# A change to a kernel

A Trainium2 kernel in raw Bass. Each change is traced through the code before it is run; then its result is given, and at the end why.

## The inputs

From the reference program:

~~~python
kernel_name = 'mk_audio_tower_d1_tok_audfeat768_r4_d629cf'
~~~

The reference program's inputs, by name, type and shape:

~~~text
x: float32 [64, 375, 192]
L0_tok_w: float32 [192, 192]
L0_attn_w_qkv: float32 [576, 192]
L0_attn_b_qkv: float32 [576]
L0_attn_w_proj: float32 [192, 192]
L0_attn_b_proj: float32 [192]
L0_attn_sw_qkv: float32 [576]
L0_attn_sw_proj: float32 [192]
L0_attn_s_a1: float32 [1]
L0_attn_s_attn: float32 [1]
L0_attn_s_a2: float32 [1]
L0_attn_s_a3: float32 [1]
L0_ffn_scale: float32 [192]
L0_ffn_gate_w: float32 [16, 192]
L0_ffn_gate_b: float32 [16]
L0_ffn_w1: float32 [16, 192, 384]
L0_ffn_b1: float32 [16, 384]
L0_ffn_w2: float32 [16, 192, 192]
L0_ffn_b2: float32 [16, 192]
~~~

## The kernel

This version passes the check below. Parts that the changes do not touch are left out, as marked.

~~~python
from contextlib import ExitStack
import concourse.bass as bass
import numpy as np
from concourse import mybir
BATCH, SEQ, C = 64, 375, 192
TOK = (SEQ - 2) // 2 + 1
REST = TOK - 128
BLOCKS = BATCH // 2
HEADS, DH = 12, 16
EXPERTS, TOPK = 16, 4
PAD = 64 - REST
REST_ROWS = ((0, REST), (64 + PAD, 128))
COLS = 384
SLOT_COL = (0, 256, 128)
KEY_COL = (0, 192 + PAD)
TILES = EXPERTS * 3 // 2
STEPS = 24
RING, LRING = 6, 3
GROUPS, GH = 3, 4
UNITS = 3 * GH
UW = TOK
SHARE = UNITS // 2
GW = UNITS * UW
W1COLS = TILES * 256 + EXPERTS
WSCALE = 64.0
MAGIC = 1.5 * 2.0**23
HMAGIC = 1536.0
BIG = 3.0e38
LIMIT, ALPHA = 7.0, 1.702
GLU_MAX = LIMIT / (1.0 + float(np.exp(-ALPHA * LIMIT)))
EPS = 1e-5
LOOP_FROM, LOOP_TO = 4, 30
LAST_BODY = BLOCKS + 2
def build(nc, a):
# ... lines 35 to 37 left out
    with ctx:
        def sb(name, shape, d):
            return ctx.enter_context(nc.sbuf_tensor(name, shape, d))
        class Signal:
            def __init__(self, name, per=1):
                self.sem, self.per = ctx.enter_context(nc.semaphore(name)), per
            def at(self, b, i=0):
                v = b * self.per + (i + 1)
                return (prep.sem, 1) if isinstance(v, int) and v <= 0 else (self.sem, v)
        def plain(eng):
            eng.sem_inc(taken.sem, 1)
        id16 = sb("id16", [128, 128], f16)
# ... lines 50 to 111 left out
        cstats = sb("cstats", [128, 3, 8], f32)
        cmv = sb("cmv", [128, 3, 2], f32)
        cvar = sb("cvar", [128, 4], f32)
        crstd = sb("crstd", [128, 4], f32)
        cvar2 = sb("cvar2", [128, 4], f32)
        crstd2 = sb("crstd2", [128, 4], f32)
        res = [sb(f"res{i}", [128, 3, C], f32) for i in range(2)]
# ... lines 119 to 129 left out
        gsr = sb("gsr", [128, 4], f32)
        gw = sb("gw", [128, 3, 48], f32)
        gh16 = sb("gh16", [128, 3, EXPERTS], f16)
        wT32 = [sb(f"wT32{i}", [48, COLS], f32) for i in range(2)]
        wT16 = [w[0:32, 0:COLS // 2].bitcast(f16) for w in wT32]
# ... lines 135 to 143 left out
        bank = [ctx.enter_context(nc.psum_tensor(f"bank{i}", [128, 512], f32)) for i in range(8)]
# ... lines 145 to 158 left out
        a_difT = Signal("a_difT", 2)
        a_sc_ps = Signal("a_sc_ps", 2)
        a_tanh = Signal("a_tanh", 2)
        a_dve = Signal("a_dve", 6)
        a_rstd = Signal("a_rstd")
        a_split = Signal("a_split", 2)
        a_xT_ps = Signal("a_xT_ps", 2)
        a_xT = Signal("a_xT", 2)
        a_qk_ps = Signal("a_qk_ps", 6)
        a_qk_lin = Signal("a_qk_lin", 6)
        a_qk_rnd = Signal("a_qk_rnd", 6)
        a_qk = Signal("a_qk", 6)
        a_v_ps = Signal("a_v_ps", 2)
        a_v_act = Signal("a_v_act", 2)
        a_v_dve = Signal("a_v_dve", 5)
        b_sc_ps = Signal("b_sc_ps", 24)
        b_y = Signal("b_y", 24)
        b_dve = Signal("b_dve", 3 * 18)
        b_sq = Signal("b_sq", 3)
        b_t4 = Signal("b_t4", 3)
        b_t4_act = Signal("b_t4_act", 3)
        b_sub = Signal("b_sub", 3)
        v_pt_ps = Signal("v_pt_ps", 12)
        v_pt = Signal("v_pt", 12)
        v_av_ps = Signal("v_av_ps", 12)
        v_lin = Signal("v_lin", 3)
        v_rnd = Signal("v_rnd", 3)
        v_o = Signal("v_o", 3)
        c_proj_ps = Signal("c_proj_ps", 2)
        c_proj = Signal("c_proj", 2)
        c_gate = Signal("c_gate")
        c_dve = Signal("c_dve", 40)
        c_rstd = Signal("c_rstd", 2)
        c_tT_ps = Signal("c_tT_ps", 2)
        c_tT = Signal("c_tT", 3)
        c_gate_ps = Signal("c_gate_ps")
        c_tanh = Signal("c_tanh")
        c_wT_ps = Signal("c_wT_ps")
        c_wT = Signal("c_wT", 2)
        d_g_ps = Signal("d_g_ps", TILES)
        d_l_ps = Signal("d_l_ps", TILES)
        d_w_ps = Signal("d_w_ps", TILES)
        d_u = Signal("d_u", TILES)
        d_v = Signal("d_v", TILES)
        d_w = Signal("d_w", TILES)
        d_p = Signal("d_p", TILES)
        d_act = Signal("d_act", TILES)
        d_y_ps = Signal("d_y_ps", TILES)
        d_sum = Signal("d_sum", 2)
        d_out = Signal("d_out")
        KAPPA, KX, NINVX, Q1OFF, CLAMP, HB, CP, KO, KP3, S3C = range(10)
        def cc(i):
            return consts[:, i:i + 1]
        def runs_a(k):
            return not isinstance(k, int) or 0 <= k + 1 < BLOCKS
        def runs(b):
            return not isinstance(b, int) or 0 <= b < BLOCKS
        def slot_cols(t2d, s):
            return t2d[:, SLOT_COL[s]:SLOT_COL[s] + 128]
        A_HD, A_H, A_STAT, A_AGG, A_VAR, A_XN = range(6)
        (B_CLIP, B_MAX, B_MCLIP, B_NEG, B_SUB, B_CLAMP, B_Q1, B_XQ, B_P2, B_R, B_E, B_S, B_S4, B_RS4, B_F4, B_T6,
         B_MASK, B_PAT) = range(18)
        NB = 18
        (C_SCALE, C_BIAS, C_RND, C_CLIP, C_H2, C_STAT, C_AGG, C_VAR, C_V1, C_V2, C_XN, C_T, C_HI, C_LO,
         C_RES, C_TOP, C_REP, C_MR, C_MASK, C_D, C_NUM, C_DEN, C_RCP, C_E1, C_E2, C_SUM, C_SR, C_W,
         C_H16, C_HI32, C_LO32) = range(31)
        NC_ = 40
        def b_steps(k, t):
            g, s = t // 8 - 1, t % 8
            b = k
            if g < 0:
                b, g = k - 1, GROUPS - 1
            return [(b, g, s)] if runs(b) else []
        def v_steps(k, t):
            if t < 0:
                return []
            b, g, i = {0: (k - 1, 1, t), 1: (k - 1, 2, t - 8), 2: (k, 0, t - 16)}[t // 8]
            return [(b, g, i)] if i < GH and runs(b) else []
        PREP_DONE = 44
        block = ctx.enter_context(nc.Block())
        def bodies(eng, body):
            for k in range(-1, LOOP_FROM):
                body(k, k % 2)
            with eng.Fori(0, (LOOP_TO - LOOP_FROM) // 2) as turn:
                body(turn * 2 + LOOP_FROM, 0)
                body(turn * 2 + (LOOP_FROM + 1), 1)
            for k in range(LOOP_TO, LAST_BODY + 1):
                body(k, k % 2)
        N_CONST = 19
        @block.sync
        def _(sp):
            for dst, src in [
                (id16[:], a["id16"]), (id32[:], a["id32"]), (sel[:], a["sel"]),
                (tokw[:, 0, :], a["tokw"][0:128, :]), (tokw[0:64, 1, :], a["tokw"][128:192, :]),
                (scal[:], a["scal"].to_broadcast([128, 4])),
                (qscale[:], a["sw_col"]), (qbias[:], a["b_col"]),
                (ee[:].rearrange("p u n -> p (u n)")[:, 0:1920].rearrange("p (t f) -> p t f", t=2), a["wqk"]),
                (flat16[0][:].bitcast(f32)[:, 0:960], a["sw_row"].to_broadcast([128, 960])),
# ... lines 257 to 264 left out
            def load_x(b):
                sp.wait_ge(*a_dve.at(b - 1, A_H))
                for i in range(2):
                    row = a["x"][b * 2 + i, :]
                    sp.dma_start(x[:, i, :], row[0:128 * 2 * C].rearrange("(n f) -> n f", f=2 * C)
                                 ).then_inc(x_loaded.sem, 16)
                    sp.dma_start(x[REST_ROWS[i][0]:REST_ROWS[i][1], 2, :],
                                 row[128 * 2 * C:TOK * 2 * C].rearrange("(n f) -> n f", f=2 * C)
                                 ).then_inc(x_loaded.sem, 16)
            def store(b):
                sp.wait_ge(*d_out.at(b))
                for i in range(2):
                    sp.dma_start(a["out"][b * 2 + i, 0:128, :], yo[:, i, :]).then_inc(stored.sem, 16)
                    sp.dma_start(a["out"][b * 2 + i, 128:TOK, :], yo[REST_ROWS[i][0]:REST_ROWS[i][1], 2, :]
                                 ).then_inc(stored.sem, 16)
            sp.wait_ge(prep.sem, 1)
            load_x(0)
            def body(k, par):
                if isinstance(k, int) and k == 0:
                    sp.wait_ge(prep.sem, PREP_DONE)
                    for c in range(9):
                        if c:
                            sp.wait_ge(w_ready.sem, c)
                        n = 768 if c < 8 else EXPERTS
                        sp.dma_start(wst[:, :, 0:n], a["w1"][:, :, 768 * c:768 * c + n]).then_inc(w_loaded.sem, 16)
                        for r in (64, 96):
# ... lines 291 to 297 left out
        def misc_jobs(k, t):
            jobs = []
            if runs(k + 1):
                A = {0: ("difT0", a_difT, 0), 1: ("difT1", a_difT, 1), 3: ("sc0", a_tanh, 0), 4: ("sc1", a_tanh, 1),
# ... lines 302 to 316 left out
        def _(pe):
            mm = nc.tensor.matmul
            last_reader = [None]
            def claim_w(k):
                if last_reader[0] is not None:
                    sig, off, i = last_reader[0]
                    pe.wait_ge(*sig.at(k + off, i))
            def misc(k, par, name, b, bpar):
                if name in ("difT0", "difT1"):
                    if name == "difT0":
                        pe.wait_ge(*a_dif.at(b))
                    for s in range(3):
                        c0, n = (0, 128) if name == "difT0" else (128, 64)
                        out = slot_cols(B_W[0:n, 0:COLS], s)
                        last = nc.tensor.transpose(out, dif[:, s, c0:c0 + n], id32[:])
                    last.then_inc(a_difT_ps.sem, 1)
                elif name in ("sc0", "sc1"):
                    pe.wait_ge(*a_difT.at(b, 1))
                    for s in ((0, 1) if name == "sc0" else (2,)):
                        o = B_W[:, 192 * (s % 2):192 * (s % 2) + 192]
                        mm(o, slot_cols(dT[:, 0, :], s), tokw[:, 0, :], start=True, stop=False)
                        last = mm(o, slot_cols(dT[0:64, 1, :], s), tokw[0:64, 1, :], start=False, stop=True)
                    last.then_inc(a_sc_ps.sem, 1)
                elif name in ("xT0", "xT1", "tT0", "tT1"):
                    A = name[0] == "x"
                    pe.wait_ge(*(a_split.at(b, 1) if A else c_dve.at(b, C_LO)))
                    ps = B_W[:].bitcast(f16)
                    for s in range(3):
                        if name[2] == "0":
                            nc.tensor.transpose(slot_cols(ps[:, 0:COLS], s), split[:, s, 0:128], id16[:])
                            last = nc.tensor.transpose(slot_cols(ps[:, COLS:2 * COLS], s), lo_main[:, s, :], id16[:])
                        else:
                            last = nc.tensor.transpose(slot_cols(ps[:, 0:COLS], s), split[:, s, 128:256], id16[:])
                    last.then_inc((a_xT_ps if A else c_tT_ps).sem, 1)
                elif name[:2] == "qk":
                    i = int(name[2])
# ... lines 353 to 357 left out
                elif name in ("v0", "v1"):
                    for s in ((0, 1) if name == "v0" else (2,)):
                        o = B_W[:, 192 * (s % 2):192 * (s % 2) + 192]
                        for j in range(3):
                            last = mm(o, slot_cols(xT[:, j, :], s), wqk[:, j // 2, 768:960], start=j == 0, stop=j == 2)
                    last.then_inc(a_v_ps.sem, 1)
                elif name in ("pr0", "pr1"):
                    pe.wait_ge(*v_o.at(b, 2))
                    for s in ((0, 1) if name == "pr0" else (2,)):
                        o = B_W[:, 192 * (s % 2):192 * (s % 2) + 192]
                        for j in range(GROUPS):
# ... lines 369 to 379 left out
                elif name == "wT":
                    pe.wait_ge(*c_dve.at(b, C_LO32))
                    plain(pe)
                    for s in range(3):
                        last = nc.tensor.transpose(slot_cols(B_W[0:48, 0:COLS], s), gw[:, s, :], id32[:])
                    last.then_inc(c_wT_ps.sem, 1)
            def body(k, par):
                d, dp = k - 2, par
                for t in range(STEPS):
                    on_d = runs(d)
                    if on_d:
# ... lines 391 to 395 left out
                        T = tT[dp]
                        c0 = 768 * (t // 3) + 128 * (t % 3)
                        def products(ps, col):
                            for n, (j, w) in enumerate([(0, w1h0), (1, w1h0), (2, w1hR), (0, w1l0), (3, w1l5)]):
                                last = mm(ps[:, 0:COLS], w[:, col:col + 128], T[:, j, :], start=n == 0, stop=n == 4)
                            return last
                        pe.wait_ge(*d_u.at(d, t - 1))
                        products(B_G, c0).then_inc(d_g_ps.sem, 1)
                    for name, b, sig, i in misc_jobs(k, t):
                        claim_w(k)
                        if name == "difT1":
                            plain(pe)
                        off = 1 if name in ("difT0", "difT1", "sc0", "sc1", "xT0", "xT1", "qk0", "qk1", "qk2", "qk3") else (
                            0 if name in ("v0", "v1", "qk4", "qk5") else -1)
                        misc(k, par, name, b, (par + off) % 2)
                        last_reader[0] = (sig, off, i)
                    if on_d:
                        pe.wait_ge(*d_v.at(d, t - 1))
                        products(B_L, c0 + 384).then_inc(d_l_ps.sem, 1)
                    b3, t3 = (d, t - 3) if t >= 3 else (d - 1, t + 21)
                    if runs(b3):
                        if t3 == 0:
                            pe.wait_ge(*d_sum.at(b3 - 1, 1))
                            for s in range(3):
                                o = (B_Y0, B_Y1)[s // 2][:, 192 * (s % 2):192 * (s % 2) + 192]
                                mm(o, slot_cols(wT32[b3 % 2 if isinstance(b3, int) else dp][32:48, :], s), b2[32:48, :],
                                   start=s != 1, stop=False, skip_group_check=True)
                        pe.wait_ge(*d_act.at(b3, t3))
# ... lines 424 to 433 left out
                    if runs(k):
                        h = t // 2
                        r0 = 32 * (h % 4)
                        Q, K = qT[par][r0:r0 + DH, h // 4, :], kT[par][r0:r0 + DH, h // 4, :]
                        pe.wait_ge(*a_qk.at(k, 2 * (h // 4) + 1))
                        pe.wait_ge(*b_y.at(k, t - 1))
                        if t % 2 == 0:
                            for b in range(2):
                                last = mm(B_SC[:, UW * b:UW * b + UW], Q[:, 256 * b:256 * b + 128],
                                          K[:, KEY_COL[b]:KEY_COL[b] + UW], start=True, stop=True)
                        else:
                            for b in range(2):
                                last = mm(B_SC[64 * b:64 * b + 64, 0:UW], Q[:, 128 + 64 * b:192 + 64 * b],
                                          K[:, KEY_COL[b]:KEY_COL[b] + UW], start=True, stop=True)
                        last.then_inc(b_sc_ps.sem, 1)
                    for bv, g, i in v_steps(k, t - 1):
                        vp = (par + (0 if t > 15 else 1)) % 2
                        V = vt[vp]
                        P = pt[i % 2][:].bitcast(bf16)
# ... lines 453 to 491 left out
        def _(sc):
            S = nc.scalar
            def body(k, par):
                d, dp = k - 2, par
                for t in range(STEPS):
# ... lines 497 to 507 left out
                    for name, b, _, _ in misc_jobs(k, t):
# ... lines 509 to 538 left out
                        elif name in ("v0", "v1", "pr0", "pr1"):
                            i = int(name[-1])
                            if name[0] == "v":
                                sc.wait_ge(*a_v_ps.at(b, i))
                                sc.wait_ge(*c_dve.at(b - 2, C_LO))
                            else:
                                sc.wait_ge(*c_proj_ps.at(b, i))
                                if runs(k):
                                    sc.wait_ge(*a_v_dve.at(k, 4))
                            n = 2 - i
                            S.copy(pf[:, 2 * i:2 * i + n, :], B_W[:, 0:192 * n].rearrange("p (s c) -> p s c", s=n)
                                   ).then_inc((a_v_act if name[0] == "v" else c_proj).sem, 1)
                        elif name == "gate":
                            sc.wait_ge(*c_gate_ps.at(b))
# ... lines 553 to 575 left out
                    if runs(k):
# ... lines 577 to 582 left out
                        if t % 2 == 0:
                            S.activation(yb[:, i:i + 2, :], B_SC[:, 0:2 * UW].rearrange("p (u n) -> p u n", u=2),
                                         ACT.Identity, scale=cc(KAPPA), bias=hmagic[:]).then_inc(b_y.sem, 1)
                        else:
                            S.activation(yb[:, i + 2, :], B_SC[:, 0:UW], ACT.Identity, scale=cc(KAPPA), bias=hmagic[:]
                                         ).then_inc(b_y.sem, 1)
# ... lines 589 to 592 left out
                    for bv, g, i in v_steps(k, t - 1):
                        if i == 3:
                            sc.wait_ge(*v_av_ps.at(bv, 4 * g + 3))
                            sc.wait_ge(*v_rnd.at(bv, g - 1))
                            S.activation(of[:], B_AV[:, 0:COLS], ACT.Identity, scale=cc(KO), bias=magic[:]
                                         ).then_inc(v_lin.sem, 1)
                    for b, g, s in b_steps(k, t):
                        if s == 1:
                            sc.wait_ge(*b_dve.at(b, NB * g + B_NEG))
                            sc16 = ai[(g + (par if t >= 8 else par + 1)) % 2]
                            for i in range(UNITS - SHARE, UNITS):
                                last = S.activation(sc16[:, i, :], sc16[:, i, :], ACT.Identity, bias=nmax[:, i:i + 1])
# ... lines 605 to 613 left out
                    if t == 3 and runs(k - 1):
                        sc.wait_ge(*a_dve.at(k - 1, A_H))
                        sc.wait_ge(*c_dve.at(k - 2, C_H2))
                        S.copy(hres[:], h1[(par + 1) % 2][:]).then_inc(a_keep.sem, 1)
                    if t == 22 and runs(k - 1):
# ... lines 619 to 622 left out
            def with_weights(k, par):
                if isinstance(k, int) and k == 0:
                    for c in range(9):
                        n = 768 if c < 8 else EXPERTS
                        sc.wait_ge(w_high.sem, c + 1)
                        S.copy(w1h0[:, 768 * c:768 * c + n], wtmp[0][:, 0:n])
                        S.copy(w1hR[:, 768 * c:768 * c + n], wtmp[1][:, 0:n]).then_inc(prep_act.sem, 1)
                    sc.wait_ge(w_ready.sem, 9)
                body(k, par)
            bodies(sc, with_weights)
        @block.gpsimd
        def _(pool):
            G = nc.gpsimd
            def tile(b, t, par):
                pool.wait_ge(*d_p.at(b, t))
                G.tensor_tensor(u[t % RING][:], u[t % RING][:], lin[t % LRING][:], ALU.mult).then_inc(d_act.sem, 1)
            def body(k, par):
                for t in range(STEPS):
                    if t == 0 and runs(k - 3):
                        tile(k - 3, TILES - 1, par)
                    if t >= 1 and runs(k - 2):
                        tile(k - 2, t - 1, par)
                    if t == 0 and runs(k + 1):
                        if not (isinstance(k, int)):
                            pool.wait_ge(x_loaded.sem, (k + 2) * 64)
                        else:
                            pool.wait_ge(x_loaded.sem, min((k + 2) * 64, 64 * BLOCKS))
                        xb = x
                        pool.wait_ge(*a_dve.at(k, A_HD))
                        pool.wait_ge(*a_difT_ps.at(k, 1))
                        G.tensor_tensor(dif[:], xb[:, :, 0:C], xb[:, :, C:2 * C], ALU.subtract).then_inc(a_dif.sem, 1)
                    if t == 4 and runs(k - 3):
                        pool.wait_ge(*d_sum.at(k - 3, 1))
                        G.tensor_tensor(yo[:], yo[:], res[(par + 1) % 2][:], ALU.add).then_inc(d_out.sem, 1)
                    if t == 7 and runs(k + 1):
                        pool.wait_ge(*a_dve.at(k + 1, A_VAR))
                        pool.wait_ge(*a_dve.at(k, A_XN))
                        G.tensor_tensor(rstd[:, 0:3], vare[:, 0:3], negh[:, 0:3], ALU.pow).then_inc(a_rstd.sem, 1)
                    if t == 16 and runs(k - 1):
                        pool.wait_ge(*c_dve.at(k - 1, C_VAR))
                        G.tensor_tensor(crstd[:, 0:3], cvar[:, 0:3], negh[:, 0:3], ALU.pow).then_inc(c_rstd.sem, 1)
                        pool.wait_ge(*c_dve.at(k - 1, C_V2))
                        G.tensor_tensor(crstd2[:, 0:3], cvar2[:, 0:3], negh[:, 0:3], ALU.pow).then_inc(c_rstd.sem, 1)
                    for b, g, s in b_steps(k, t):
                        if s == 5:
                            pool.wait_ge(*b_dve.at(b, NB * g + B_RS4))
                            plain(pool)
                            for i in range(UNITS - SHARE):
                                last = G.tensor_scalar(ee[:, i, :], ee[:, i, :], rs4[:, i:i + 1], 1.0, ALU.mult, ALU.mult)
                            last.then_inc(b_t4.sem, 1)
            pool.wait_ge(prep.sem, PREP_DONE)
            bodies(pool, body)
        @block.vector
        def _(ve):
            V = nc.vector
            n_prep = [0]
            def step(ins):
                n_prep[0] += 1
                ins.then_inc(prep.sem, 1)
                ve.wait_ge(prep.sem, n_prep[0])
            for tl in (x, *h1, dT, xT, qT[0], qT[1], kT[0], kT[1], vt[0], vt[1], pat, tT[0], tT[1],
                       res[0], res[1], hres, gs, vare, rstd, cvar, crstd, cvar2, crstd2):
                V.memset(tl[:], 0.0)
            step(V.memset(magic[:], MAGIC))
            for tl in (tT[0], tT[1]):
                V.memset(tl[64:65, 3, :], 1.0)
                V.memset(tl[96:97, 3, :], 1.0)
            V.memset(g20[:], BIG)
            V.memset(rep8[:], BIG)
            V.memset(hmagic[:], HMAGIC)
            V.memset(lift[:], (LIMIT - 1.0) * WSCALE)
            step(V.memset(negh[:], -0.5))
            ve.wait_ge(ld_const.sem, 16 * N_CONST)
            step(V.reciprocal(iscal[:], scal[:]))
# ... lines 697 to 699 left out
            def ts(out, in0, sc1, sc2, op0, op1=ALU.bypass):
                if op1 == ALU.bypass:
                    return V.tensor_scalar(out, in0, sc1, None, op0)
                return V.tensor_scalar(out, in0, sc1, sc2, op0, op1)
            def floor(out, src):
                step(ts(tmq, src, MAGIC, MAGIC, ALU.add, ALU.subtract))
                step(V.tensor_tensor(tmr, tmq, src, ALU.is_gt))
                step(V.tensor_tensor(out, tmq, tmr, ALU.subtract))
            step(ts(tmp, s1, s1, 0.25, ALU.mult, ALU.mult))
            step(V.tensor_tensor(cc(KAPPA), tmp, ia, ALU.mult))
# ... lines 710 to 714 left out
            step(ts(cc(NINVX), tmp, -1.0, None, ALU.mult))
            step(ts(cc(Q1OFF), tmp, 0.5, HMAGIC - 0.5, ALU.mult, ALU.add))
            step(ts(tmp, ia, 0.96963238 / 0.35815147, None, ALU.mult))
            floor(bf_, tmp)
# ... lines 719 to 721 left out
            step(V.tensor_tensor(tmp, cc(HB), cc(HB), ALU.mult))
            step(V.tensor_tensor(cc(CP), cf, tmp, ALU.subtract))
            step(ts(tmp, cf, 1.0, 2.0**47, ALU.min, ALU.mult))
            step(ts(cc(KO), tmp, s1, i2, ALU.mult, ALU.mult))
# ... lines 726 to 735 left out
            for t_ in range(2):
                step(V.tensor_tensor(yw[:, t_, :], yw[:, t_, :], ys, ALU.mult))
            step(ts(yw, yw, MAGIC, MAGIC, ALU.add, ALU.subtract))
            step(ts(wqk[:], yw, 127.0, -128.0, ALU.min, ALU.max))
            ew = flat16[1][:].bitcast(f32)[:, 0:576].rearrange("p (t f) -> p t f", t=3)
            for t_ in range(3):
                step(V.tensor_tensor(ew[:, t_, :], ew[:, t_, :], pr, ALU.mult))
            step(ts(ew, ew, MAGIC, MAGIC, ALU.add, ALU.subtract))
            step(ts(wp[:], ew, 127.0, -128.0, ALU.min, ALU.max))
            step(V.memset(bst[64:128, :], 0.0))
            assert n_prep[0] == PREP_DONE, n_prep[0]
            def norm(b, src, stt, agg, base_sig, i_stat, i_agg):
                for s in range(3):
                    last = V.bn_stats(stt[:, s, 0:6], src[:, s, :])
                last.then_inc(base_sig.sem, 1)
                ve.wait_ge(*base_sig.at(b, i_stat))
                plain(ve)
                for s in range(3):
                    last = V.bn_aggr(agg[:, s, :], stt[:, s, 0:6])
                last.then_inc(base_sig.sem, 1)
                ve.wait_ge(*base_sig.at(b, i_agg))
            def stage_a_pool(b, par, hp):
                ve.wait_ge(*a_tanh.at(b, 1))
                V.scalar_tensor_tensor(th[:], th[:], 1.0, dif[:], ALU.add, ALU.mult).then_inc(a_dve.sem, 1)
                ve.wait_ge(*a_dve.at(b, A_HD))
                ve.wait_ge(*a_keep.at(b - 2))
                V.scalar_tensor_tensor(h1[hp][:], th[:], 0.5, x[:, :, C:2 * C], ALU.mult, ALU.add
                                       ).then_inc(a_dve.sem, 1)
                ve.wait_ge(*a_dve.at(b, A_H))
                norm(b, h1[hp], stats, mv, a_dve, A_STAT, A_AGG)
                ts(vare[:, 0:3], mv[:, :, 1], EPS, None, ALU.add).then_inc(a_dve.sem, 1)
            def stage_a_split(b, hp):
                ve.wait_ge(*a_rstd.at(b))
                ve.wait_ge(*c_tT_ps.at(b - 3, 1))
                for s in range(3):
                    last = ts(xn[:, s, :], h1[hp][:, s, :], mv[:, s, 0:1], rstd[:, s:s + 1], ALU.subtract, ALU.mult)
                last.then_inc(a_dve.sem, 1)
                ve.wait_ge(*a_dve.at(b, A_XN))
                V.tensor_copy(hi, xn[:]).then_inc(a_split.sem, 1)
                ve.wait_ge(*a_split.at(b, 0))
                V.tensor_tensor(lo_rest, xn[:, :, 128:C], hi[:, :, 128:C], ALU.subtract)
                V.tensor_tensor(lo_main, xn[:, :, 0:128], hi[:, :, 0:128], ALU.subtract).then_inc(a_split.sem, 1)
            def round_qk(b, par, i):
                dst = (qT, kT)[i % 2][par][:, i // 2, :]
                ve.wait_ge(*a_qk.at(b, i - 1))
                ve.wait_ge(*a_qk_lin.at(b, i))
                ts(qr[:], qf[:], MAGIC, MAGIC, ALU.add, ALU.subtract).then_inc(a_qk_rnd.sem, 1)
                ve.wait_ge(*a_qk_rnd.at(b, i))
                if i < 2:
                    ve.wait_ge(*b_sc_ps.at(b - 2, 23))
                ts(dst, qr[:], 127.0, -128.0, ALU.min, ALU.max).then_inc(a_qk.sem, 1)
            def values(b, par):
                ve.wait_ge(*a_v_act.at(b, 1))
                ve.wait_ge(*v_av_ps.at(b - 2, 11))
                def row(j):
                    return vrow[:, j, :].unsqueeze(1).to_broadcast([128, 3, C])
                V.tensor_tensor(vf[:], vf[:], row(0), ALU.mult).then_inc(a_v_dve.sem, 1)
                ve.wait_ge(*a_v_dve.at(b, 0))
                V.tensor_tensor(vf[:], vf[:], row(1), ALU.add).then_inc(a_v_dve.sem, 1)
                ve.wait_ge(*a_v_dve.at(b, 1))
                ts(vf[:], vf[:], MAGIC, MAGIC, ALU.add, ALU.subtract).then_inc(a_v_dve.sem, 1)
                ve.wait_ge(*a_v_dve.at(b, 2))
                ts(vf[:], vf[:], 127.0, -128.0, ALU.min, ALU.max).then_inc(a_v_dve.sem, 1)
# ... lines 799 to 803 left out
                last.then_inc(a_v_dve.sem, 1)
            def softmax_part(b, g, s, par):
                sc16, pp = ai[(g + par) % 2], pat
                sem = b_dve.sem
                if s == 0:
                    ve.wait_ge(*b_y.at(b, 8 * g + 7))
                    ts(sc16[:], sc16[:], HMAGIC, -128.0, ALU.subtract, ALU.max).then_inc(sem, 1)
                    ve.wait_ge(*b_dve.at(b, NB * g + B_CLIP))
                    V.tensor_reduce(rmax[:], sc16[:], AX.X, ALU.max).then_inc(sem, 1)
                    ve.wait_ge(*b_dve.at(b, NB * g + B_MAX))
                    ts(rmax[:], rmax[:], 127.0, None, ALU.min).then_inc(sem, 1)
                    ve.wait_ge(*b_dve.at(b, NB * g + B_MCLIP))
                    ts(nmax[:], rmax[:], -1.0, None, ALU.mult).then_inc(sem, 1)
                elif s == 1:
                    n = UNITS - SHARE
                    V.tensor_tensor(sc16[:, 0:n, :], sc16[:, 0:n, :], rmax[:, 0:n].unsqueeze(2).to_broadcast([128, n, UW]),
                                    ALU.subtract).then_inc(sem, 1)
                elif s == 2:
                    ve.wait_ge(*b_dve.at(b, NB * g + B_SUB))
                    ve.wait_ge(*b_sub.at(b, g))
                    ts(sc16[:], sc16[:], 0.0, cc(CLAMP), ALU.min, ALU.max).then_inc(sem, 1)
                    ve.wait_ge(*b_dve.at(b, NB * g + B_CLAMP))
                    ts(q1[:], sc16[:], cc(NINVX), cc(Q1OFF), ALU.mult, ALU.add).then_inc(sem, 1)
                    ve.wait_ge(*b_dve.at(b, NB * g + B_Q1))
                    ts(xq[:], q1[:], HMAGIC, cc(KX), ALU.subtract, ALU.mult).then_inc(sem, 1)
                    ve.wait_ge(*b_dve.at(b, NB * g + B_XQ))
                    ts(q1[:].bitcast(i16), q1[:], -128.0, (HMAGIC + 127.0) * 128.0, ALU.mult, ALU.add).then_inc(sem, 1)
                    ve.wait_ge(*b_dve.at(b, NB * g + B_P2))
                    V.tensor_tensor(xq[:], sc16[:], xq[:], ALU.add).then_inc(sem, 1)
                elif s == 4:
                    ve.wait_ge(*b_sq.at(b, g))
                    V.scalar_tensor_tensor(ee[:], ee[:], cc(CP), q1[:].bitcast(bf16), ALU.add, ALU.mult).then_inc(sem, 1)
                    ve.wait_ge(*b_dve.at(b, NB * g + B_E))
                    V.tensor_reduce(rsum[:], ee[:], AX.X, ALU.add).then_inc(sem, 1)
                    ve.wait_ge(*b_dve.at(b, NB * g + B_S))
                    ts(rsum[:], rsum[:], 0.25, None, ALU.mult).then_inc(sem, 1)
                    ve.wait_ge(*b_dve.at(b, NB * g + B_S4))
                    V.reciprocal(rs4[:], rsum[:]).then_inc(sem, 1)
                elif s == 6:
                    ve.wait_ge(*b_t4.at(b, g))
                    ve.wait_ge(*b_t4_act.at(b, g))
                    hi = ee[:].rearrange("p u n -> p (u n)").bitcast(u16).rearrange("p (n w) -> p n w", w=2)[:, :, 1]
                    ts(f4.rearrange("p u n -> p (u n)"), hi, 0x3F80, 0, ALU.bitwise_and, ALU.bitwise_or).then_inc(sem, 1)
                    ve.wait_ge(*b_dve.at(b, NB * g + B_F4))
                    V.scalar_tensor_tensor(ee[:], f4.bitcast(bf16), 6.0, ee[:], ALU.subtract, ALU.mult).then_inc(sem, 1)
                    ve.wait_ge(*b_dve.at(b, NB * g + B_T6))
                elif s == 7:
                    ve.wait_ge(*v_pt_ps.at(b, 4 * (g - 1) + 3))
                    hi = ee[:].rearrange("p u n -> p (u n)").bitcast(u16).rearrange("p (n w) -> p n w", w=2)[:, :, 1]
                    ts(pp[:, 0:GW].bitcast(u16), hi, 0x7F80, 0, ALU.bitwise_and, ALU.bitwise_or).then_inc(sem, 1)
                    ve.wait_ge(*b_dve.at(b, NB * g + B_MASK))
                    ts(pp[:, 0:GW], pp[:, 0:GW], 115.0 * 128.0, 0.0, ALU.subtract, ALU.max).then_inc(sem, NB - 17)
            def attention_out(b, g):
                ve.wait_ge(*v_o.at(b, g - 1))
                ve.wait_ge(*v_lin.at(b, g))
                ts(orr[:], of[:], MAGIC, -128.0, ALU.subtract, ALU.max).then_inc(v_rnd.sem, 1)
                ve.wait_ge(*v_rnd.at(b, g))
                if g == 0:
                    ve.wait_ge(*c_proj_ps.at(b - 1, 1))
                ts(oT[:, g, :], orr[:], 127.0, None, ALU.min).then_inc(v_o.sem, 1)
            def c_residual(b):
                sem = c_dve.sem
                ve.wait_ge(*a_keep.at(b))
                ve.wait_ge(*c_proj.at(b, 1))
                V.tensor_tensor(pf[:], pf[:], prow[:, 0, :].unsqueeze(1).to_broadcast([128, 3, C]), ALU.mult).then_inc(sem, 1)
                ve.wait_ge(*c_dve.at(b, C_SCALE))
                V.tensor_tensor(pf[:], pf[:], prow[:, 1, :].unsqueeze(1).to_broadcast([128, 3, C]), ALU.add).then_inc(sem, 1)
                ve.wait_ge(*c_dve.at(b, C_BIAS))
                ts(pf[:], pf[:], MAGIC, MAGIC, ALU.add, ALU.subtract).then_inc(sem, 1)
                ve.wait_ge(*c_dve.at(b, C_RND))
                ts(pf[:], pf[:], 127.0, -128.0, ALU.min, ALU.max).then_inc(sem, 1)
                ve.wait_ge(*c_dve.at(b, C_CLIP))
                V.scalar_tensor_tensor(h2[:], pf[:], s3, hres[:], ALU.mult, ALU.add).then_inc(sem, 1)
                ve.wait_ge(*c_dve.at(b, C_H2))
                norm(b, h2, cstats, cmv, c_dve, C_STAT, C_AGG)
                ts(cvar[:, 0:3], cmv[:, :, 1], EPS, None, ALU.add).then_inc(sem, 1)
            def c_rms(b):
                sem = c_dve.sem
                ve.wait_ge(*c_rstd.at(b, 0))
                V.tensor_tensor(cvar2[:, 0:3], cmv[:, :, 1], crstd[:, 0:3], ALU.mult).then_inc(sem, 1)
                ve.wait_ge(*c_dve.at(b, C_V1))
                V.tensor_tensor(cvar2[:, 0:3], cvar2[:, 0:3], crstd[:, 0:3], ALU.mult).then_inc(sem, 1)
            def c_split(b, rp):
                sem = c_dve.sem
                if not isinstance(b, int) or b + 2 < BLOCKS:
                    ve.wait_ge(*a_xT_ps.at(b + 2, 1))
                for s in range(3):
                    last = ts(cn[:, s, :], h2[:, s, :], cmv[:, s, 0:1], crstd[:, s:s + 1], ALU.subtract, ALU.mult)
                last.then_inc(sem, 1)
                ve.wait_ge(*c_dve.at(b, C_XN))
                ve.wait_ge(*c_rstd.at(b, 1))
                for s in range(3):
                    last = ts(ct[:, s, :], cn[:, s, :], crstd2[:, s:s + 1], None, ALU.mult)
                last.then_inc(sem, 1)
                ve.wait_ge(*c_dve.at(b, C_T))
                V.tensor_copy(hi, ct[:]).then_inc(sem, 1)
                ve.wait_ge(*c_dve.at(b, C_HI))
                V.tensor_tensor(lo_rest, ct[:, :, 128:C], hi[:, :, 128:C], ALU.subtract)
                V.tensor_tensor(lo_main, ct[:, :, 0:128], hi[:, :, 0:128], ALU.subtract).then_inc(sem, 1)
                V.tensor_tensor(res[rp][:], h2[:], cn[:], ALU.add).then_inc(sem, 1)
            def c_top(b):
                sem = c_dve.sem
                ve.wait_ge(*c_gate.at(b))
                plain(ve)
                for s in range(3):
                    last = V.max(top8[:, s, :], g20[:, s, 0:EXPERTS])
                last.then_inc(sem, 1)
                ve.wait_ge(*c_dve.at(b, C_TOP))
                V.tensor_copy(rep8[:, :, 0:TOPK], top8[:, :, 0:TOPK]).then_inc(sem, 1)
                ve.wait_ge(*c_dve.at(b, C_REP))
                plain(ve)
                for s in range(3):
                    last = V.match_replace(gz[:, s, :], rep8[:, s, :], g20[:, s, :], -BIG)
                last.then_inc(sem, 1)
                ve.wait_ge(*c_dve.at(b, C_MR))
                V.tensor_tensor(gm[:], gz[:, :, 0:EXPERTS], g20[:, :, 0:EXPERTS], ALU.is_lt).then_inc(sem, 1)
                V.tensor_tensor(gd[:], g20[:, :, 0:EXPERTS], top8[:, :, 0:1].to_broadcast([128, 3, EXPERTS]), ALU.subtract
                                ).then_inc(sem, 1)
            def c_weights(b):
                sem = c_dve.sem
                ve.wait_ge(*c_tanh.at(b))
                ts(gn[:], gt[:], 1.0, None, ALU.add).then_inc(sem, 1)
                ts(gr[:], gt[:], -1.0, 1.0, ALU.mult, ALU.add).then_inc(sem, 1)
                ve.wait_ge(*c_dve.at(b, C_DEN))
                V.reciprocal(gr[:], gr[:]).then_inc(sem, 1)
                ve.wait_ge(*c_dve.at(b, C_RCP))
                V.tensor_tensor(gn[:], gn[:], gr[:], ALU.mult).then_inc(sem, 1)
                ve.wait_ge(*c_dve.at(b, C_E1))
                V.tensor_tensor(gn[:], gn[:], gm[:], ALU.mult).then_inc(sem, 1)
                ve.wait_ge(*c_dve.at(b, C_E2))
                V.tensor_reduce(gs[:, 0:3], gn[:], AX.X, ALU.add).then_inc(sem, 1)
                ve.wait_ge(*c_dve.at(b, C_SUM))
                V.reciprocal(gsr[:, 0:3], gs[:, 0:3]).then_inc(sem, 1)
                ve.wait_ge(*c_dve.at(b, C_SR))
                V.tensor_tensor(gw[:, :, 32:48], gn[:], gsr[:, 0:3].unsqueeze(2).to_broadcast([128, 3, EXPERTS]), ALU.mult
                                ).then_inc(sem, 1)
                ve.wait_ge(*c_dve.at(b, C_W))
                V.tensor_copy(gh16[:], gw[:, :, 32:48]).then_inc(sem, 1)
                ve.wait_ge(*c_dve.at(b, C_H16))
                V.tensor_copy(gw[:, :, 0:16], gh16[:]).then_inc(sem, 1)
                V.tensor_tensor(gw[:, :, 16:32], gw[:, :, 32:48], gh16[:], ALU.subtract).then_inc(sem, 1 + NC_ - 31)
            def tile(b, t):
                ve.wait_ge(*d_v.at(b, t))
                ts(lin[t % LRING][:], lin[t % LRING][:], 2.0 * LIMIT * WSCALE, (1.0 - LIMIT) * WSCALE, ALU.min, ALU.add)
                ve.wait_ge(*d_w.at(b, t))
                V.scalar_tensor_tensor(u[t % RING][:], u[t % RING][:], GLU_MAX, wb[t % LRING][:], ALU.min, ALU.mult
                                       ).then_inc(d_p.sem, 1)
            def split_weights():
                for c in range(9):
                    n = 768 if c < 8 else EXPERTS
                    cs = slice(768 * c, 768 * c + n)
                    ve.wait_ge(w_loaded.sem, 48 * (c + 1))
                    for i in range(2):
                        ts(wtmp[i][:, 0:n], wst[:, i, 0:n], lnscale[:, i:i + 1], WSCALE, ALU.mult, ALU.mult)
                    if c < 8:
                        ts(bs[64:128, 0:384], bst[64:128, 0:384], WSCALE, None, ALU.mult)
                        last = ts(bs[64:128, 384:768], bst[64:128, 384:768], 1.0, WSCALE, ALU.add, ALU.mult)
                    else:
                        last = ts(bs[64:128, 0:n], bst[64:128, 0:n], WSCALE, None, ALU.mult)
                    last.then_inc(w_high.sem, 1)
                    ve.wait_ge(w_high.sem, c + 1)
                    V.tensor_copy(w1l5[64:96, cs], bs[64:96, 0:n])
                    V.tensor_copy(bh[96:128, 0:n], bs[96:128, 0:n]).then_inc(w_split.sem, 1)
                    ve.wait_ge(w_split.sem, c + 1)
                    ve.wait_ge(prep_act.sem, c + 2)
                    V.tensor_tensor(w1l5[96:128, cs], bs[96:128, 0:n], bh[96:128, 0:n], ALU.subtract)
                    V.tensor_tensor(w1l0[:, cs], wtmp[0][:, 0:n], w1h0[:, cs], ALU.subtract)
                    V.tensor_tensor(w1l5[0:64, cs], wtmp[1][0:64, 0:n], w1hR[0:64, cs], ALU.subtract
                                    ).then_inc(w_ready.sem, 1)
            def body(k, par):
                if isinstance(k, int) and k == 0:
                    split_weights()
                d, dp = k - 2, par
                for t in range(STEPS):
                    if t == 0 and runs(d - 1):
                        tile(d - 1, TILES - 1)
                    if t >= 1 and runs(d):
                        tile(d, t - 1)
                    for b, g, s in b_steps(k, t):
                        softmax_part(b, g, s, par if t >= 8 else (par + 1) % 2)
                    if t == 5 and runs(k + 1):
                        stage_a_pool(k + 1, (par + 1) % 2, (par + 1) % 2)
                    if t == 8 and runs(k + 1):
                        stage_a_split(k + 1, (par + 1) % 2)
                    if t in (12, 14, 18, 23) and runs(k + 1):
                        round_qk(k + 1, (par + 1) % 2, (12, 14, 18, 23).index(t))
                    if t in (7, 9) and runs(k):
                        round_qk(k, par, 4 + t // 9)
                    if t == 6 and runs(k):
                        values(k, par)
                    if t == 21 and runs(k):
                        attention_out(k, 0)
                    if t in (5, 13) and runs(k - 1):
                        attention_out(k - 1, 1 + t // 13)
                    if runs(k - 1):
                        if t == 16:
                            c_residual(k - 1)
                        if t == 16:
                            c_rms(k - 1)
                        if t == 17:
                            c_split(k - 1, (par + 1) % 2)
                        if t == 21:
                            c_top(k - 1)
                        if t == 22:
                            c_weights(k - 1)
            bodies(ve, body)
def constants():
    sel = np.zeros((32, TILES, 128), np.float16)
    for pair in range(EXPERTS // 2):
        for j in range(3):
            for half in range(2):
                e = 2 * pair + (j if j < 2 else half)
                for part in (0, EXPERTS):
                    sel[part + e, 3 * pair + j, 64 * half:64 * half + 64] = 1.0 / WSCALE
    vmask = np.zeros((128, 2), np.float32)
    for b, (first, end) in enumerate(REST_ROWS):
        vmask[first:end, b] = 2.0**64
    return {"vmask": vmask, "id16": np.eye(128, dtype=np.float16), "id32": np.eye(128, dtype=np.float32),
            "sel": sel.reshape(32, TILES * 128)}
def expert_columns(w):
    halves = w.reshape(*w.shape[:-2], EXPERTS // 2, 2, 2, C)
    main = np.moveaxis(halves[..., 0:128], -3, -2)
    rest = np.moveaxis(halves[..., 128:C], -3, -2)
    main = main.reshape(*main.shape[:-2], 256)
    rest = rest.reshape(*rest.shape[:-2], 128)
    out = np.concatenate([main, rest], axis=-1)
    return out.reshape(*w.shape[:-2], EXPERTS * 384)
def rows_128_64(w):
    return np.stack([w[0:128], np.concatenate([w[128:192], w[128:192]])], axis=1)
def pad_heads(w):
    z = np.zeros((HEADS, 32) + w.shape[1:], w.dtype)
    z[:, 0:DH] = w.reshape((HEADS, DH) + w.shape[1:])
    return z.reshape((HEADS * 32,) + w.shape[1:])
def kernel(**inputs):
    import concourse.bacc as bacc
    from concourse.bass_utils import run_bass_kernel_spmd
    i = {n: np.asarray(v) for n, v in inputs.items()}
    g = lambda n: i[n]
    wqkv, sw, bq = g("L0_attn_w_qkv"), g("L0_attn_sw_qkv"), g("L0_attn_b_qkv")
    wq, wk, wv = (wqkv[C * n:C * n + C] for n in range(3))
    def pad_scale(s):
        z = np.ones((HEADS, 32), s.dtype)
        z[:, 0:DH] = s.reshape(HEADS, DH)
        return z.reshape(-1)
# ... lines 1048 to 1071 left out
    def cols(v):
        return np.concatenate([pad_heads(v[0:C]), pad_heads(v[C:2 * C])]).reshape(6, 128).T
# ... lines 1074 to 1076 left out
    aps = {n: nc.dram_tensor(f"in_{n}", v.shape, mybir.dt.from_np(v.dtype), kind="ExternalInput").ap()
           for n, v in arrays.items()}
    aps["out"] = nc.dram_tensor("out_0", (BATCH, TOK, C), mybir.dt.float32, kind="ExternalOutput").ap()
# ... lines 1080 to 1083 left out
~~~

## The check

Each version is built for the chip and then run in the instruction-level simulator with its race detector on. The run must end, and the outputs must be finite and agree with the reference within bounds. A version can fail by a data race, a semaphore race, a deadlock, NaN or inf, wrong values, a read of memory that it has not written, or a refusal by the build. The simulator fills memory that was never written with NaN and refuses most reads of bytes that still belong to an earlier tile.

## Change 1, to the kernel above

~~~diff
--- before.py
+++ after.py
@@ -188,7 +188,7 @@
         c_proj = Signal("c_proj", 2)
         c_gate = Signal("c_gate")
         c_dve = Signal("c_dve", 40)
-        c_rstd = Signal("c_rstd", 2)
+        c_rstd = Signal("c_rstd", 4)
         c_tT_ps = Signal("c_tT_ps", 2)
         c_tT = Signal("c_tT", 3)
         c_gate_ps = Signal("c_gate_ps")
@@ -219,9 +219,9 @@
         (B_CLIP, B_MAX, B_MCLIP, B_NEG, B_SUB, B_CLAMP, B_Q1, B_XQ, B_P2, B_R, B_E, B_S, B_S4, B_RS4, B_F4, B_T6,
          B_MASK, B_PAT) = range(18)
         NB = 18
-        (C_SCALE, C_BIAS, C_RND, C_CLIP, C_H2, C_STAT, C_AGG, C_VAR, C_V1, C_V2, C_XN, C_T, C_HI, C_LO,
+        (C_SCALE, C_BIAS, C_RND, C_CLIP, C_H2, C_STAT, C_AGG, C_VAR, C_XN, C_T, C_HI, C_LO,
          C_RES, C_TOP, C_REP, C_MR, C_MASK, C_D, C_NUM, C_DEN, C_RCP, C_E1, C_E2, C_SUM, C_SR, C_W,
-         C_H16, C_HI32, C_LO32) = range(31)
+         C_H16, C_HI32, C_LO32) = range(29)
         NC_ = 40
         def b_steps(k, t):
             g, s = t // 8 - 1, t % 8
@@ -661,7 +661,13 @@
                     if t == 16 and runs(k - 1):
                         pool.wait_ge(*c_dve.at(k - 1, C_VAR))
                         G.tensor_tensor(crstd[:, 0:3], cvar[:, 0:3], negh[:, 0:3], ALU.pow).then_inc(c_rstd.sem, 1)
-                        pool.wait_ge(*c_dve.at(k - 1, C_V2))
+                        pool.wait_ge(*c_rstd.at(k - 1, 0))
+                        G.tensor_tensor(cvar2[:, 0:3], crstd[:, 0:3], crstd[:, 0:3], ALU.mult).then_inc(c_rstd.sem, 1)
+                        pool.wait_ge(*c_rstd.at(k - 1, 1))
+                        plain(pool)
+                        G.tensor_scalar(cvar2[:, 0:3], cvar2[:, 0:3], -EPS, 1.0 + EPS, ALU.mult, ALU.add
+                                        ).then_inc(c_rstd.sem, 1)
+                        pool.wait_ge(*c_rstd.at(k - 1, 2))
                         G.tensor_tensor(crstd2[:, 0:3], cvar2[:, 0:3], negh[:, 0:3], ALU.pow).then_inc(c_rstd.sem, 1)
                     for b, g, s in b_steps(k, t):
                         if s == 5:
@@ -877,21 +883,16 @@
                 ve.wait_ge(*c_dve.at(b, C_H2))
                 norm(b, h2, cstats, cmv, c_dve, C_STAT, C_AGG)
                 ts(cvar[:, 0:3], cmv[:, :, 1], EPS, None, ALU.add).then_inc(sem, 1)
-            def c_rms(b):
-                sem = c_dve.sem
-                ve.wait_ge(*c_rstd.at(b, 0))
-                V.tensor_tensor(cvar2[:, 0:3], cmv[:, :, 1], crstd[:, 0:3], ALU.mult).then_inc(sem, 1)
-                ve.wait_ge(*c_dve.at(b, C_V1))
-                V.tensor_tensor(cvar2[:, 0:3], cvar2[:, 0:3], crstd[:, 0:3], ALU.mult).then_inc(sem, 1)
             def c_split(b, rp):
                 sem = c_dve.sem
                 if not isinstance(b, int) or b + 2 < BLOCKS:
                     ve.wait_ge(*a_xT_ps.at(b + 2, 1))
+                ve.wait_ge(*c_rstd.at(b, 0))
                 for s in range(3):
                     last = ts(cn[:, s, :], h2[:, s, :], cmv[:, s, 0:1], crstd[:, s:s + 1], ALU.subtract, ALU.mult)
                 last.then_inc(sem, 1)
                 ve.wait_ge(*c_dve.at(b, C_XN))
-                ve.wait_ge(*c_rstd.at(b, 1))
+                ve.wait_ge(*c_rstd.at(b, 3))
                 for s in range(3):
                     last = ts(ct[:, s, :], cn[:, s, :], crstd2[:, s:s + 1], None, ALU.mult)
                 last.then_inc(sem, 1)
@@ -941,7 +942,7 @@
                 V.tensor_copy(gh16[:], gw[:, :, 32:48]).then_inc(sem, 1)
                 ve.wait_ge(*c_dve.at(b, C_H16))
                 V.tensor_copy(gw[:, :, 0:16], gh16[:]).then_inc(sem, 1)
-                V.tensor_tensor(gw[:, :, 16:32], gw[:, :, 32:48], gh16[:], ALU.subtract).then_inc(sem, 1 + NC_ - 31)
+                V.tensor_tensor(gw[:, :, 16:32], gw[:, :, 32:48], gh16[:], ALU.subtract).then_inc(sem, 1 + NC_ - 29)
             def tile(b, t):
                 ve.wait_ge(*d_v.at(b, t))
                 ts(lin[t % LRING][:], lin[t % LRING][:], 2.0 * LIMIT * WSCALE, (1.0 - LIMIT) * WSCALE, ALU.min, ALU.add)
@@ -979,8 +980,6 @@
                         tile(d - 1, TILES - 1)
                     if t >= 1 and runs(d):
                         tile(d, t - 1)
-                    for b, g, s in b_steps(k, t):
-                        softmax_part(b, g, s, par if t >= 8 else (par + 1) % 2)
                     if t == 5 and runs(k + 1):
                         stage_a_pool(k + 1, (par + 1) % 2, (par + 1) % 2)
                     if t == 8 and runs(k + 1):
@@ -998,14 +997,14 @@
                     if runs(k - 1):
                         if t == 16:
                             c_residual(k - 1)
-                        if t == 16:
-                            c_rms(k - 1)
                         if t == 17:
                             c_split(k - 1, (par + 1) % 2)
                         if t == 21:
                             c_top(k - 1)
                         if t == 22:
                             c_weights(k - 1)
+                    for b, g, s in b_steps(k, t):
+                        softmax_part(b, g, s, par if t >= 8 else (par + 1) % 2)
             bodies(ve, body)
 def constants():
     sel = np.zeros((32, TILES, 128), np.float16)
~~~

### Trace

1. The diff, hunk by hunk.
- `c_rstd = Signal("c_rstd", 4)`: two increments per block become four.
- `C_V1, C_V2` leave the list, with `range(29)`. Later names drop by two and `NC_` stays 40.
- Pool, t == 16: the wait on `C_V2` goes. Added are a square into `cvar2`, a `tensor_scalar` on `cvar2` behind `plain(pool)`, and waits on `c_rstd` 0, 1 and 2. The pow into `crstd2` remains.
- Vector: `c_rms` is removed. `c_split` waits for `c_rstd` 0 before `cn` and for 3 before `ct`.
- `c_weights`: the last increment is `1 + NC_ - 29`.
- Vector body: `softmax_part` moves from just after `tile` to the end of each step, and the call of `c_rms` goes.

2. Does `c_dve` still total 40 per block? With 29 names, `C_LO32` is 28, so 28 single increments precede the last one, which adds 1 + 40 - 29 = 12. The total is 40. `c_residual` gives SCALE to H2 (5), then STAT, AGG and VAR, indices 0 to 7. `c_split` gives XN 8, T 9, HI 10, LO 11, RES 12. `c_top` gives TOP, REP, MR, MASK, D as 13 to 17. `c_weights` gives NUM 18 through HI32 27, then LO32 28. Each name matches its position. `at(b, C_LO32)` is 40b + 29, which the 12-step jump from 40b + 28 satisfies only through the last subtract.

3. Does `c_rstd` count to 4? Pool increments at pow, square, affine, pow: four. For b = 0 the values are 1, 2, 3, 4; for b = 15 they are 61 to 64; for b = 31 they end at 128. Only pool increments it, and each operation waits for its predecessor, so no other increment can meet a wait. Vector's `at(b, 3)` = 4b + 4 needs the second pow. Uses of `c_rstd` in left-out lines cannot be seen.

4. Are the pool reads ordered? The square reads `crstd` after `pool.wait_ge(*c_rstd.at(k - 1, 0))`; the affine step and the pow likewise wait for index 1 and index 2. The Trainium skill's GPSIMD engine reference warns that consecutive Pool instructions do not act as a barrier between cores; the semaphore waits settle that here. `plain(pool)` sits between a wait and the `tensor_scalar`; it raises `taken` only, and the program-order wait still precedes the operation.

5. Are there overwrites across blocks? `cvar2` is now written by pool only, after the prep memset that `pool.wait_ge(prep.sem, PREP_DONE)` covers. Block b+1's first pool write follows `c_dve.at(b+1, C_VAR)`. Vector reaches that after waiting `c_rstd.at(b, 3)`, so the old pow has finished reading `cvar2`. For `crstd`, the vector read in `cn` is followed by the wait for `C_XN`, before the later VAR. For `crstd2`, the read in `ct` is followed by the wait for `C_T`. `cvar` is rewritten for b+1 only after vector saw `c_rstd.at(b, 0)`. `cmv` is read by vector alone. All are ordered.

6. Did a removed wait carry something else? `c_rms` waited for `c_rstd` 0, and that wait now stands in `c_split` ahead of the read of `crstd`. The wait for `C_V1` protected only `cvar2`. Pool's wait for `C_V2` protected `cvar2`, whose vector writer is gone.

7. Is the value right? Before, `cvar2` = var·rstd², that is var/(var+eps), with no epsilon added. Now it is 1 + eps - eps·rstd², that is var/(var+eps) + eps. The relative change in `crstd2` is about 5e-6 at unit variance, and it is one factor per token. Could it go negative? The largest rstd² is 1/eps = 1e5, giving about 1e-5, while fp32 rounding near 1 is about 1e-7. It stays positive, so pow gives no NaN, even at zero variance, where the old form would have been 0 to the -0.5.

8. Are the operands legal? They are [128,3] fp32 slices in SBUF with immediate scalars. GPSIMD touches no PSUM. The form `tensor_scalar(..., ALU.mult, ALU.mult)` already runs on pool; the new one uses mult and add.

9. Can the moved `softmax_part` deadlock? The question is whether an item now ahead of it waits on that same softmax part. Parts 3 and 5 are empty.
- t = 6: `values(k)` waits for `a_v_act` and for `v_av_ps` of k-2. Part 6 only feeds part 7.
- t = 7: `round_qk(k, 4)` waits for `a_qk_lin`. Part 7's pattern is first wanted by PE at t = 8, through `v_steps(k, 8)`.
- t = 8: `stage_a_split` needs `a_rstd`, from pool at t = 7 after VAR at t = 5. Pool's part 5 at t = 5 needs RS4 from t = 4.
- t = 12 and t = 14: `round_qk(k+1, 0)` and `(k+1, 1)` wait for scalar's misc work. Parts 4 and 6 feed pool or scalar no earlier than their own step, and scalar's misc loop stands before its `b_steps` loop.

10. t = 16, middle trip k = 10: `c_residual(9)` waits for `a_keep(9)` (scalar, t = 3) and for `c_proj(9, 1)`. The latter needs PE's projection, which needs `v_o(9, 2)`, given by vector at t = 13. Part 0 of (10, 1) now follows. Its NEG is wanted by scalar at t = 17, after the misc loop there. So a cycle would need the pr1 job later than t = 17; `misc_jobs` is partly left out. Pool's `c_rstd` chain at t = 16 needs only VAR from vector, which precedes part 0.

11. t = 17: `c_split` needs `a_xT_ps(11, 1)` and the pool chain, which has no softmax input. Part 1 follows, then part 2 at t = 18 behind `round_qk(11, 2)`. Scalar's square of this group needs `B_R`, after its misc work of t = 18. At t = 22, `c_weights` needs `c_tanh`; the scalar block `t == 22` comes after its `b_steps`, but part 6 on vector consumes `b_t4_act` and its printed results go to vector. At t = 23, part 7 of (k, 1) is used by PE in the next body at t = 0. At t = 21 and t = 13 the part is 5, so nothing moves. In the first trips and the last bodies the `runs` guards are the same.

12. Does the reorder open a hazard? Part 1 reads `rmax` after MCLIP was waited on in part 0; part 2 waits for `B_SUB` and `b_sub`; part 7 waits for `v_pt_ps` before writing `pat`. The other functions carry their own waits and share no printed buffer with softmax. `hi` in softmax is local. Aliases in left-out declarations cannot be checked. Scalar's refill of `ai` at t = 8 concerns the slot whose part 2 ran at t = 2; its wait is left out, but the signal counts are unchanged since softmax's own order is kept.

13. Weighing. No fault follows from the printed lines. The riskiest new access is pool's read and rewrite of `cvar2`, closed by `pool.wait_ge(*c_rstd.at(k - 1, 1))` and by the wait for index 2. The remaining doubt is a cycle through the unseen slots of `misc_jobs`, chiefly pr1 at t = 16. The forecast is that the version passes.

Verdict before the run: it passes the check (chance of passing: 86 in 100).

### Result

The version passed the check.

## Why change 1 passed

A near version failed with a data race:

~~~text
RaceCondition: Single-core race (core 0)
READ(crstd) without proper synchronization with prior op WRITE(crstd) which is Pool instruction #36, but this READ is only synchronized with Pool instructions through #35.
Prior Instruction I-11216 :  PL TensorTensor wait:S[c_dve]>=8 out=[dt.float32@crstd_set:[[4, 128], [1, 3]]] in=[dt.float32@cvar_set:[[4, 128], [1, 3]], dt.float32@negh_set:[[4, 128], [1, 3]]] op=AluOpType.pow  update:S[c_rstd]++1
[cut]
~~~

From that version to this one:

~~~diff
--- before.py
+++ after.py
@@ -888,4 +888,5 @@
                 if not isinstance(b, int) or b + 2 < BLOCKS:
                     ve.wait_ge(*a_xT_ps.at(b + 2, 1))
+                ve.wait_ge(*c_rstd.at(b, 0))
                 for s in range(3):
                     last = ts(cn[:, s, :], h2[:, s, :], cmv[:, s, 0:1], crstd[:, s:s + 1], ALU.subtract, ALU.mult)
~~~

The easiest break is the first read of `crstd`. Before the change, `c_rms` held `ve.wait_ge(*c_rstd.at(b, 0))`, and `c_split` relied on that earlier wait on the same queue. Removing `c_rms` removes it. The version restores it in `c_split`, directly before `cn` is computed with `crstd[:, s:s + 1]`.

The near version differs only by lacking that line. Its message names the pair's writer: I-11216, a Pool pow waiting for `c_dve` at 8, which is block 0's `C_VAR` (index 7). Pool #36 writes `crstd`, while the read is synchronized only through #35. The read is most likely the first `cn` step, since the message is cut before the reader. The remaining `c_rstd.at(b, 3)` wait comes after `cn`, too late to protect it.

The rule comes from the message and the code: a cross-engine read needs a wait that covers its writer. On the Pool side, the waits for indices 0, 1 and 2 order the four-step chain, and `c_rstd` gains exactly 4 per block. `c_dve` still totals 28 + 12 = 40. The run shows that moving `softmax_part` causes no deadlock in the simulator.

On a chip. No chip run of this version is shown, and a pass in the simulator leaves that open.

The trace in hindsight. The forecast was right. Step 6 decided it: it tied the removed `c_rms` wait to the one now "ahead of the read of `crstd`", the exact line the near version lacks. Step 5 closed reuse of the small buffers across blocks. Step 13 ranked `cvar2` as the riskiest access, while the near run demonstrates the danger on `crstd`; its waits for `cvar2` are nonetheless real. Steps 9 to 12 rested partly on left-out job slots, waits and aliases. The pass settles their deadlock and race doubts for the simulator. The numerical estimate in step 7 is confirmed only to the extent that outputs stayed within bounds; its zero-variance case was not separately shown.

To carry over. When a helper is deleted because its arithmetic moves to another engine, list the waits inside it and find which later reads on its queue relied on them. Each such read needs a wait placed before it, and a later wait on the same semaphore does not serve.
